# Half-width start of layer 0, and layer 1's PE schedule reordered with a borrowed PSUM bank and a deferred last group

A Trainium2 kernel in raw Bass, reviewed for correctness before it was run.

## The reference

~~~python
import numpy as np
import jax
import jax.numpy as jnp
def _softmax(x, axis=-1):
    return jax.nn.softmax(x, axis=axis)
def _gelu(x):
    return jax.nn.gelu(x, approximate=True)
def _silu(x):
    return jax.nn.silu(x)
def _sigmoid(x):
    return jax.nn.sigmoid(x)
def _layernorm(x, axis=-1, eps=1e-05):
    m = jnp.mean(x, axis=axis, keepdims=True)
    v = jnp.var(x, axis=axis, keepdims=True)
    return (x - m) / jnp.sqrt(v + eps)
def _scatter_add(tgt, idx, src, axis=0):
    return tgt.at[idx].add(src)
def _segment_sum(src, seg, n):
    return jax.ops.segment_sum(src, seg, n)
kernel_name = 'mk_cond_resid_d2_seqx_r4_1578d0'
def setup_inputs(seed: int=0):
    np.random.seed(seed)
    _w = jnp.asarray
    def _rec_inputs():
        import jax
        import jax.numpy as jnp
        _rk = jax.random.key(seed)
        x = 7.22e-05 + 1 * jax.random.normal(jax.random.fold_in(_rk, 1), (8, 256, 1024), jnp.float32)
        _lenS = 256 - jax.random.randint(jax.random.fold_in(_rk, 7), (8,), 0, max(1, 256 // 4) + 1, jnp.int32)
        _lenS2 = 256 - jax.random.randint(jax.random.fold_in(_rk, 8), (8,), 0, max(1, 256 // 4) + 1, jnp.int32)
        condB_coeff = 0.00219231 + 0.0100837 * jax.random.normal(jax.random.fold_in(_rk, 11), (8,), jnp.float32)
        itok_B_0_23 = jax.random.randint(jax.random.fold_in(_rk, 13), (8,), 0, 24, jnp.int32)
        _validS = jnp.arange(256)[None, :] < _lenS[:, None]
        _validS2 = jnp.arange(256)[None, :] < _lenS2[:, None]
        _causal = jnp.tril(jnp.ones((256, 256), dtype=bool))
        mask_Bx4096x4096_ik1 = jnp.where(jnp.ones((8, 1024, 1024), dtype=bool), 1, 0).astype(jnp.int32)
        return (x, condB_coeff, itok_B_0_23, mask_Bx4096x4096_ik1)
    x, condB_coeff, itok_B_0_23, mask_Bx4096x4096_ik1 = _rec_inputs()
    def _L0_cond_setup():
        import jax, jax.numpy as jnp
        import numpy as np
        B, S, D_IN, D_OUT = (4, 128, 1024, 1024)
        key = jax.random.key(seed)
        k1, k2, k3, k4, k5 = jax.random.split(key, 5)
        hidden_states = jax.random.normal(k1, (B, S, D_IN), dtype=jnp.float32)
        W = jax.random.normal(k2, (D_OUT, D_IN), dtype=jnp.float32) * 0.02
        b = jax.random.normal(k3, (D_OUT,), dtype=jnp.float32) * 0.02
        coeff = jax.random.normal(k4, (B,), dtype=jnp.float32) * 0.01
        mask = jax.random.randint(k5, (B, D_IN, D_OUT), 0, 2, dtype=jnp.int32)
        return {'hidden_states': hidden_states, 'W': W, 'b': b, 'coeff': coeff, 'mask': mask}
    _L0_cond_all = _L0_cond_setup()
    _L0_cond_in = {k: v for k, v in _L0_cond_all.items() if k in ('W', 'b')}
    del _L0_cond_all
    def _L1_cond_setup():
        import jax, jax.numpy as jnp
        import numpy as np
        R = 16
        ALPHA = 32
        SCALING = ALPHA / R
        SLOTS = 32
        IN_F = 1024
        OUT_F = 1024
        B, T = (8, 256)
        key = jax.random.key(seed)
        k1, k2, k3, k4, k5, k6 = jax.random.split(key, 6)
        x = jax.random.normal(k1, (B, T, IN_F), dtype=jnp.float32)
        adapter_mapping = jax.random.randint(k2, (B,), 0, SLOTS, dtype=jnp.int32)
        W = jax.random.normal(k3, (OUT_F, IN_F), dtype=jnp.float32) * 0.02
        b = jax.random.normal(k4, (OUT_F,), dtype=jnp.float32) * 0.02
        lora_As = jax.random.normal(k5, (SLOTS, IN_F, R), dtype=jnp.float32) * 0.02
        lora_Bs = jax.random.normal(k6, (SLOTS, R, OUT_F), dtype=jnp.float32) * 0.02
        return {'x': x, 'adapter_mapping': adapter_mapping, 'W': W, 'b': b, 'lora_As': lora_As, 'lora_Bs': lora_Bs}
    _L1_cond_all = _L1_cond_setup()
    _L1_cond_in = {k: v for k, v in _L1_cond_all.items() if k in ('W', 'b', 'lora_As', 'lora_Bs')}
    del _L1_cond_all
    return {'x': x, 'condB_coeff': condB_coeff, 'itok_B_0_23': itok_B_0_23, 'mask_Bx4096x4096_ik1': mask_Bx4096x4096_ik1, 'L0_cond_W': _L0_cond_in['W'], 'L0_cond_b': _L0_cond_in['b'], 'L1_cond_W': _L1_cond_in['W'], 'L1_cond_b': _L1_cond_in['b'], 'L1_cond_lora_As': _L1_cond_in['lora_As'], 'L1_cond_lora_Bs': _L1_cond_in['lora_Bs']}
def reference(x, condB_coeff, itok_B_0_23, mask_Bx4096x4096_ik1, L0_cond_W, L0_cond_b, L1_cond_W, L1_cond_b, L1_cond_lora_As, L1_cond_lora_Bs):
    import jax
    import jax.numpy as jnp
    def _L0_cond_ref(hidden_states, W, b, coeff, mask):
        import jax, jax.numpy as jnp
        import numpy as np
        B, S, D_IN, D_OUT = (4, 128, 1024, 1024)
        output = jnp.einsum('bsi,oi->bso', hidden_states, W) + b
        sign = (2 * mask - 1).astype(hidden_states.dtype)
        diff = jnp.einsum('bsi,bio->bso', hidden_states, sign)
        return output + diff * coeff[:, None, None]
    def _L1_cond_ref(x, adapter_mapping, W, b, lora_As, lora_Bs):
        import jax, jax.numpy as jnp
        import numpy as np
        R = 16
        ALPHA = 32
        SCALING = ALPHA / R
        SLOTS = 32
        IN_F = 1024
        OUT_F = 1024
        B, T = (8, 256)
        base_out = jnp.einsum('bti,oi->bto', x, W) + b
        A = lora_As[adapter_mapping]
        Bm = lora_Bs[adapter_mapping]
        lora_h = jnp.einsum('bti,bir->btr', x, A)
        lora_out = jnp.einsum('btr,bro->bto', lora_h, Bm)
        return base_out + lora_out * SCALING
    x = x + _L0_cond_ref(x, L0_cond_W, L0_cond_b, condB_coeff, mask_Bx4096x4096_ik1)
    x = x + _L1_cond_ref(x, itok_B_0_23, L1_cond_W, L1_cond_b, L1_cond_lora_As, L1_cond_lora_Bs)
    return x
_drawn_inputs = setup_inputs
def setup_inputs(seed=0):
    import zlib
    import numpy as np
    out = dict(_drawn_inputs(seed))
    spreads = {}
    factors = {'L0_cond_b': 3.411, 'L1_cond_b': 4.716}
    for name, (base, spread) in spreads.items():
        noise = np.random.default_rng([zlib.crc32(name.encode()), seed]).standard_normal(out[name].shape)
        drawn = base * np.exp(spread * noise) if base else spread * noise
        out[name] = jnp.asarray(drawn.astype(out[name].dtype))
    for name, factor in factors.items():
        out[name] = (out[name] * factor).astype(out[name].dtype)
    return out
~~~

## The kernel before

This version passed the check below.

~~~python
from contextlib import ExitStack
import concourse.bass as bass
from concourse import mybir
ALU = mybir.AluOpType
ACT = mybir.ActivationFunctionType
F32 = mybir.dt.float32
F32R = mybir.dt.float32r
I32 = mybir.dt.int32
P = 128
BANK = 512
RING = 4
SCALING = 2.0
def cond_residual_two_layers(nc, x, coeff, slot_ids, mask, w0, b0, w1, b1, lora_a, lora_b, out):
    NB, _, KT, T = x.shape
    D = KT * P
    SLOTS, _, _, R = lora_a.shape
    ST = T // P
    PAIR = BANK // T
    XG = KT // PAIR
    NG = 3
    EDGES = (0, 352, 696, R + D)
    LR = 4 * R
    KS = LR + 2
    assert PAIR == 2 and ST == 2 and XG == 4 and LR == 64 and KT == 2 * RING and NB > 2
    with ExitStack() as ctx:
        def sb(name, shape, dt):
            return ctx.enter_context(nc.sbuf_tensor(name, shape, dt))
        def sem(name):
            return ctx.enter_context(nc.semaphore(name))
        ident = sb("ident", [P, P], F32)
        coeff_all = sb("coeff_all", [P, NB], F32)
        coeff_two = sb("coeff_two", [P, NB], F32)
        coeff_neg = sb("coeff_neg", [P, NB], F32)
        ids = sb("ids", [1, NB], I32)
        b0_cols = sb("b0_cols", [P, KT], F32)
        w0_t = sb("w0_t", [P, KT, D], F32)
        w1_hi = sb("w1_hi", [P, KT, R + D], F32R)
        w1_lo = sb("w1_lo", [P, KT, R + D], F32R)
        ring = sb("ring", [P, RING, D], I32)
        sums = ring[:].bitcast(F32)
        wc_hi = sb("wc_hi", [P, RING, D], F32R)
        wc_lo = sb("wc_lo", [P, RING, D], F32R)
        x_raw = sb("x_raw", [P, KT, T], F32)
        x_two = sb("x_two", [P, KT, 2, T], F32R)
        y_two = sb("y_two", [P, 2, 2, KT, T], F32R)
        a_raw = sb("a_raw", [P, KT, R], F32)
        b_raw = sb("b_raw", [P, D], F32)
        b_stack = sb("b_stack", [P, D], F32R)
        h_rows = sb("h_rows", [P, ST, KS], F32R)
        h_stack = sb("h_stack", [KS, T], F32R)
        z_rows = sb("z_rows", [P, ST, D], F32)
        y_ps = [ctx.enter_context(nc.psum_tensor(f"y_ps{j}", [P, BANK], F32)) for j in range(XG)]
        z_ps = [ctx.enter_context(nc.psum_tensor(f"z_ps{j}", [P, BANK], F32)) for j in range(NG)]
        t_ps = ctx.enter_context(nc.psum_tensor("t_ps", [P, BANK], F32))
        coeff_in = sem("coeff_in")
        b0_in = sem("b0_in")
        ids_in = sem("ids_in")
        b1_in = sem("b1_in")
        x_in = [sem(f"x_in{g}") for g in range(XG)]
        w0_in = [sem(f"w0_in{k}") for k in range(KT)]
        ring_in = [sem(f"ring_in{j}") for j in range(RING)]
        lora_in = sem("lora_in")
        z_out = [sem(f"z_out{s}") for s in range(ST)]
        ident_zero = sem("ident_zero")
        ident_done = sem("ident_done")
        coeff_done = sem("coeff_done")
        table_used = sem("table_used")
        ones_done = sem("ones_done")
        w0_diag = sem("w0_diag")
        w1_diag = sem("w1_diag")
        b1_done = sem("b1_done")
        lora_hi_done = sem("lora_hi_done")
        lora_lo_done = sem("lora_lo_done")
        w1_hi_done = sem("w1_hi_done")
        w1_lo_done = sem("w1_lo_done")
        x_hi_done = sem("x_hi_done")
        x_lo_done = sem("x_lo_done")
        sum_done = sem("sum_done")
        wc_hi_done = sem("wc_hi_done")
        wc_lo_done = sem("wc_lo_done")
        block_used = sem("block_used")
        y_full = sem("y_full")
        y_hi_done = sem("y_hi_done")
        y_lo_done = sem("y_lo_done")
        h_full = sem("h_full")
        h_hi_done = sem("h_hi_done")
        h_lo_done = sem("h_lo_done")
        ht_ps = sem("ht_ps")
        h_stacked = sem("h_stacked")
        z_full = sem("z_full")
        z_done = sem("z_done")
        out_v = out.rearrange("b (s p) n -> b s p n", p=P)
        mask_v = mask.rearrange("b (k p) o -> b k p o", p=P)
        def mask_entry(b, k):
            return KT * b + k + (KT if b > 0 else 0)
        def w1_entry(k):
            return KT + k
        def need(eng, s, n):
            if n > 0:
                eng.wait_ge(s, n)
        def ring_filled(eng, e):
            eng.wait_ge(ring_in[e % RING], 16 * (e // RING + 1))
        def block_read(eng, b, k):
            if k < 0:
                b, k = b - 1, k + KT
            if b < 0:
                return
            if k == KT - 1:
                eng.wait_ge(y_full, XG * (b + 1))
            else:
                eng.wait_ge(block_used, (KT - 1) * b + k + 1)
        block = ctx.enter_context(nc.Block())
        @block.sync
        def _(sp):
            def ring_free(e):
                e -= RING
                if e < 0:
                    return
                if e < KT:
                    sp.wait_ge(wc_lo_done, e + 1)
                elif e < 2 * KT:
                    sp.wait_ge(w1_lo_done, e - KT + 1)
                else:
                    sp.wait_ge(wc_lo_done, e - KT + 1)
            def load_mask(b, k):
                e = mask_entry(b, k)
                ring_free(e)
                sp.dma_start(ring[:, e % RING, :], mask_v[b, k]).then_inc(ring_in[e % RING], 16)
            def load_w1(k):
                e = w1_entry(k)
                ring_free(e)
                sp.dma_start(sums[:, e % RING, :], w1[k]).then_inc(ring_in[e % RING], 16)
            def load_w0(k):
                sp.dma_start(w0_t[:, k, :], w0[k]).then_inc(w0_in[k], 16)
            def load_x(b, g):
                need(sp, x_lo_done, XG * (b - 1) + g + 1)
                sp.dma_start(x_raw[:, PAIR * g:PAIR * (g + 1), :],
                             x[b, :, PAIR * g:PAIR * (g + 1), :]).then_inc(x_in[g], 16)
            def load_lora(b):
                slot = sp.value_load(ids[0:1, b:b + 1], min_val=0, max_val=SLOTS - 1)
                need(sp, lora_lo_done, 2 * b)
                sp.dma_start(a_raw[:], lora_a[bass.ds(slot, 1)].rearrange("a p k r -> (a p) k r")).then_inc(lora_in, 16)
                for j in range(4):
                    sp.dma_start(b_raw[j * R:(j + 1) * R, :],
                                 lora_b[bass.ds(slot, 1)].rearrange("a r o -> (a r) o")).then_inc(lora_in, 16)
            for k in range(KT):
                load_w0(k)
                load_mask(0, k)
                if k % PAIR == 0:
                    load_x(0, k // PAIR)
            sp.wait_ge(ids_in, 16)
            load_lora(0)
            for k in range(KT):
                load_w1(k)
            for b in range(1, NB):
                for g in range(XG):
                    load_x(b, g)
                for k in range(RING):
                    load_mask(b, k)
                load_lora(b)
                for k in range(RING, KT):
                    load_mask(b, k)
        @block.gpsimd
        def _(pool):
            pool.memset(ident[:], 0.0).then_inc(ident_zero, 1)
            pool.wait_ge(ident_zero, 1)
            pool.affine_select(ident[:], ident[:], compare_op=ALU.not_equal, fill=1.0, base=0,
                               pattern=[[-1, P]], channel_multiplier=1).then_inc(ident_done, 1)
            pool.wait_ge(ident_done, 1)
            pool.wait_ge(coeff_in, 16)
            pool.tensor_scalar(coeff_two[:], coeff_all[:], 2.0, None, ALU.mult).then_inc(coeff_done, 1)
            pool.tensor_scalar(coeff_neg[:], coeff_all[:], -1.0, None, ALU.mult).then_inc(coeff_done, 1)
            for k in range(KT):
                pool.wait_ge(w0_in[k], 16)
                blk = w0_t[:, k, k * P:(k + 1) * P]
                pool.tensor_tensor(blk, blk, ident[:], ALU.add).then_inc(w0_diag, 1)
            def lora_low(b):
                pool.wait_ge(lora_hi_done, 2 * (b + 1))
                pool.tensor_tensor(w1_lo[:, :, 0:R], a_raw[:], w1_hi[:, :, 0:R].bitcast(F32),
                                   ALU.subtract).then_inc(lora_lo_done, 1)
                pool.wait_ge(lora_lo_done, 2 * b + 1)
                pool.tensor_tensor(b_stack[2 * R:LR, :], b_raw[2 * R:LR, :],
                                   b_stack[2 * R:LR, :].bitcast(F32), ALU.subtract).then_inc(lora_lo_done, 1)
            pool.wait_ge(w0_diag, KT)
            pool.wait_ge(b1_in, 32)
            pool.tensor_copy(b_stack[LR:KS, :], b_raw[LR:KS, :]).then_inc(b1_done, 1)
            pool.wait_ge(b1_done, 1)
            pool.tensor_tensor(b_stack[LR:KS, :], b_raw[LR:KS, :], b_stack[LR:KS, :].bitcast(F32),
                               ALU.subtract).then_inc(b1_done, 1)
            pool.wait_ge(b1_done, 2)
            pool.tensor_copy(b_stack[LR:LR + 1, :], b_raw[LR:LR + 1, :]).then_inc(b1_done, 1)
            pool.wait_ge(b1_done, 3)
            for k in range(KT):
                e = w1_entry(k)
                ring_filled(pool, e)
                blk = sums[:, e % RING, k * P:(k + 1) * P]
                pool.tensor_tensor(blk, blk, ident[:], ALU.add).then_inc(w1_diag, 1)
            for b in range(NB):
                lora_low(b)
        @block.tensor
        def _(pe):
            def warm_up(n):
                for _ in range(n):
                    pe.transpose(t_ps[:, 0:P], ident[:], ident[:])
            def layer0_high(b, k):
                pe.wait_ge(x_lo_done, XG * b + k // PAIR + 1)
                pe.wait_ge(wc_hi_done, KT * b + k + 1)
                for o in range(KT):
                    if k == 0 and o % PAIR == 0:
                        need(pe, y_lo_done, KT * (b - 1) + o + PAIR)
                    ys = y_ps[o // PAIR][:, (o % PAIR) * T:(o % PAIR + 1) * T]
                    w = wc_hi[:, k % RING, o * P:(o + 1) * P]
                    for n in range(2):
                        pe.matmul(ys, w, x_two[:, k, n, :], start=(k == 0 and o % PAIR == 0 and n == 0),
                                  stop=False, skip_group_check=True)
            def layer0_low(b, k):
                pe.wait_ge(wc_lo_done, KT * b + k + 1)
                for o in range(KT):
                    ys = y_ps[o // PAIR][:, (o % PAIR) * T:(o % PAIR + 1) * T]
                    w = wc_lo[:, k % RING, o * P:(o + 1) * P]
                    ins = pe.matmul(ys, w, x_two[:, k, 0, :], start=False, stop=(k == KT - 1), skip_group_check=True)
                    if k == KT - 1 and o % PAIR == PAIR - 1:
                        ins.then_inc(y_full, 1)
                if k < KT - 1:
                    ins.then_inc(block_used, 1)
            def layer0(b):
                for k in range(KT):
                    layer0_high(b, k)
                    layer0_low(b, k)
            def layer1_group(b, s, g, ks=range(KT)):
                if ks[0] == 0:
                    need(pe, z_done, NG * (ST * b + s - 1) + g + 1)
                    if b == 0 and s == 0 and g == 0:
                        pe.wait_ge(w1_lo_done, KT)
                    if s == 0 and g == 0:
                        pe.wait_ge(lora_lo_done, 2 * (b + 1))
                y_hi, y_lo = y_two[:, b % 2, 0], y_two[:, b % 2, 1]
                for k in ks:
                    if s == 0 and g == 0:
                        pe.wait_ge(y_lo_done, KT * b + k + 1)
                    for n, (ys, w) in enumerate(((y_hi, w1_hi), (y_hi, w1_lo), (y_lo, w1_hi))):
                        ins = pe.matmul(z_ps[g][:, 0:EDGES[g + 1] - EDGES[g]], ys[:, k, s * P:(s + 1) * P],
                                        w[:, k, EDGES[g]:EDGES[g + 1]],
                                        start=(k == 0 and n == 0), stop=(g == 0 and k == KT - 1 and n == 2),
                                        skip_group_check=True)
                if g == 0 and ks[-1] == KT - 1:
                    ins.then_inc(h_full, 1)
            def turn_h(b, s):
                if b == 0 and s == 0:
                    pe.wait_ge(ones_done, 1)
                pe.wait_ge(h_hi_done, 2 * (ST * b + s + 1))
                pe.wait_ge(h_lo_done, 2 * (ST * b + s + 1))
                need(pe, h_stacked, ST * b + s)
                pe.transpose(t_ps[0:KS, 0:P], h_rows[:, s, :].bitcast(F32), ident[:]).then_inc(ht_ps, 1)
            def close_group(b, s, g):
                lo = R if g == 0 else 0
                if b == 0 and s == 0 and g == 0:
                    pe.wait_ge(b1_done, 3)
                if g == 0:
                    pe.wait_ge(h_stacked, ST * b + s + 1)
                pe.matmul(z_ps[g][:, lo:EDGES[g + 1] - EDGES[g]], h_stack[0:KS, s * P:(s + 1) * P],
                          b_stack[0:KS, EDGES[g] + lo - R:EDGES[g + 1] - R],
                          start=False, stop=True, skip_group_check=True).then_inc(z_full, 1)
            def layer1(b):
                for s in range(ST):
                    layer1_group(b, s, 0)
                    layer1_group(b, s, 1, range(KT // 2))
                    turn_h(b, s)
                    layer1_group(b, s, 1, range(KT // 2, KT))
                    close_group(b, s, 0)
                    close_group(b, s, 1)
                    layer1_group(b, s, 2)
                    close_group(b, s, 2)
            pe.wait_ge(ident_done, 1)
            warm_up(30)
            for b in range(NB):
                layer0(b)
                layer1(b)
        @block.scalar
        def _(act):
            def weights_high(b, k):
                act.wait_ge(sum_done, KT * b + k + 1)
                block_read(act, b, k - RING)
                act.activation(wc_hi[:, k % RING, :], sums[:, mask_entry(b, k) % RING, :], ACT.Identity,
                               bias=coeff_neg[:, b:b + 1]).then_inc(wc_hi_done, 1)
            def w1_high(k):
                e = w1_entry(k)
                ring_filled(act, e)
                act.wait_ge(w1_diag, k + 1)
                act.activation(w1_hi[:, k, R:R + D], sums[:, e % RING, :], ACT.Copy).then_inc(w1_hi_done, 1)
            def x_high(b, g):
                act.wait_ge(x_in[g], 16 * (b + 1))
                if b > 0:
                    block_read(act, b - 1, PAIR * g + PAIR - 1)
                act.activation(x_two[:, PAIR * g:PAIR * (g + 1), 0, :], x_raw[:, PAIR * g:PAIR * (g + 1), :],
                               ACT.Copy).then_inc(x_hi_done, 1)
            def y_high(b, g):
                act.wait_ge(y_full, XG * b + g + 1)
                for o in range(PAIR * g, PAIR * (g + 1)):
                    act.activation(y_two[:, b % 2, 0, o, :], y_ps[g][:, (o % PAIR) * T:(o % PAIR + 1) * T],
                                   ACT.Identity, bias=b0_cols[:, o:o + 1]).then_inc(y_hi_done, 1)
            def h_high(b, s):
                act.wait_ge(h_full, ST * b + s + 1)
                for n in (0, 2):
                    act.activation(h_rows[:, s, n * R:(n + 1) * R], z_ps[0][:, 0:R], ACT.Copy,
                                   scale=SCALING).then_inc(h_hi_done, 1)
            def h_copy(b, s):
                act.wait_ge(ht_ps, ST * b + s + 1)
                act.activation(h_stack[:, s * P:(s + 1) * P], t_ps[0:KS, 0:P], ACT.Copy).then_inc(h_stacked, 1)
            def z_copy(b, s, g):
                act.wait_ge(z_full, NG * (ST * b + s) + g + 1)
                if g == 0:
                    need(act, z_out[s], 16 * b)
                lo = R if g == 0 else 0
                act.activation(z_rows[:, s, EDGES[g] + lo - R:EDGES[g + 1] - R],
                               z_ps[g][:, lo:EDGES[g + 1] - EDGES[g]], ACT.Copy).then_inc(z_done, 1)
            def store(b, s, g0=0, g1=NG):
                act.wait_ge(z_done, NG * (ST * b + s) + g1)
                lo, hi = max(EDGES[g0] - R, 0), EDGES[g1] - R
                act.dma_start(out_v[b, s][:, lo:hi], z_rows[:, s, lo:hi]).then_inc(z_out[s], 16)
            def lora_high(b):
                act.wait_ge(lora_in, 16 * 5 * (b + 1))
                need(act, z_full, NG * ST * b)
                act.activation(w1_hi[:, :, 0:R], a_raw[:], ACT.Copy).then_inc(lora_hi_done, 1)
                act.activation(b_stack[0:LR, :], b_raw[0:LR, :], ACT.Copy).then_inc(lora_hi_done, 1)
            act.dma_start(coeff_all[:], coeff).then_inc(coeff_in, 16)
            act.dma_start(ids[:], slot_ids).then_inc(ids_in, 16)
            act.dma_start(b0_cols[:], b0).then_inc(b0_in, 16)
            for j in range(2):
                act.dma_start(b_raw[LR + j:LR + j + 1, :], b1).then_inc(b1_in, 16)
            act.wait_ge(ones_done, 1)
            act.activation(h_rows[:, 0, 0:2], h_rows[:, 0, LR:KS].bitcast(F32), ACT.Identity).then_inc(table_used, 1)
            act.wait_ge(table_used, 1)
            act.wait_ge(coeff_done, 2)
            for k in range(KT):
                if k % PAIR == 0:
                    x_high(0, k // PAIR)
                weights_high(0, k)
            for k in range(RING):
                w1_high(k)
            lora_high(0)
            act.wait_ge(b0_in, 16)
            for g in range(XG):
                y_high(0, g)
            for k in range(RING, KT):
                w1_high(k)
            for b in range(1, NB):
                a = b - 1
                h_high(a, 0)
                x_high(b, 0)
                x_high(b, 1)
                h_copy(a, 0)
                x_high(b, 2)
                x_high(b, 3)
                weights_high(b, 0)
                z_copy(a, 0, 0)
                z_copy(a, 0, 1)
                weights_high(b, 1)
                z_copy(a, 0, 2)
                store(a, 0)
                h_high(a, 1)
                weights_high(b, 2)
                h_copy(a, 1)
                weights_high(b, 3)
                z_copy(a, 1, 0)
                z_copy(a, 1, 1)
                z_copy(a, 1, 2)
                store(a, 1)
                lora_high(b)
                for k in range(RING, KT):
                    weights_high(b, k)
                for g in range(XG):
                    y_high(b, g)
            a = NB - 1
            for s in range(ST):
                h_high(a, s)
                h_copy(a, s)
                z_copy(a, s, 0)
                z_copy(a, s, 1)
                store(a, s, 0, 2)
                z_copy(a, s, 2)
                store(a, s, 2, 3)
            for s in range(ST):
                act.wait_ge(z_out[s], 16 * (NB + 1))
        @block.vector
        def _(dve):
            def weights_sum(b, k):
                e = mask_entry(b, k)
                ring_filled(dve, e)
                if b == 0:
                    dve.wait_ge(w0_diag, k + 1)
                dve.scalar_tensor_tensor(out=sums[:, e % RING, :], in0=ring[:, e % RING, :],
                                         scalar=coeff_two[:, b:b + 1], in1=w0_t[:, k, :],
                                         op0=ALU.mult, op1=ALU.add).then_inc(sum_done, 1)
            def weights_low(b, k):
                dve.wait_ge(wc_hi_done, KT * b + k + 1)
                dve.wait_ge(sum_done, KT * b + k + 1)
                dve.scalar_tensor_tensor(out=wc_lo[:, k % RING, :], in0=sums[:, mask_entry(b, k) % RING, :],
                                         scalar=coeff_neg[:, b:b + 1], in1=wc_hi[:, k % RING, :].bitcast(F32),
                                         op0=ALU.add, op1=ALU.subtract).then_inc(wc_lo_done, 1)
            def step(b, k):
                if k < KT - 1:
                    weights_sum(b, k + 1)
                weights_low(b, k)
            def w1_low(k):
                dve.wait_ge(w1_hi_done, k + 1)
                dve.tensor_tensor(w1_lo[:, k, R:R + D], sums[:, w1_entry(k) % RING, :],
                                  w1_hi[:, k, R:R + D].bitcast(F32), ALU.subtract).then_inc(w1_lo_done, 1)
            def x_low(b, g):
                dve.wait_ge(x_hi_done, XG * b + g + 1)
                dve.tensor_tensor(x_two[:, PAIR * g:PAIR * (g + 1), 1, :], x_raw[:, PAIR * g:PAIR * (g + 1), :],
                                  x_two[:, PAIR * g:PAIR * (g + 1), 0, :].bitcast(F32),
                                  ALU.subtract).then_inc(x_lo_done, 1)
            def y_low(b, g):
                dve.wait_ge(y_hi_done, KT * b + PAIR * (g + 1))
                for o in range(PAIR * g, PAIR * (g + 1)):
                    dve.scalar_tensor_tensor(out=y_two[:, b % 2, 1, o, :],
                                             in0=y_ps[g][:, (o % PAIR) * T:(o % PAIR + 1) * T],
                                             scalar=b0_cols[:, o:o + 1], in1=y_two[:, b % 2, 0, o, :].bitcast(F32),
                                             op0=ALU.add, op1=ALU.subtract).then_inc(y_lo_done, 1)
            def h_low(b, s):
                dve.wait_ge(h_hi_done, 2 * (ST * b + s + 1))
                for n in (1, 3):
                    dve.scalar_tensor_tensor(out=h_rows[:, s, n * R:(n + 1) * R], in0=z_ps[0][:, 0:R], scalar=SCALING,
                                             in1=h_rows[:, s, 0:R].bitcast(F32),
                                             op0=ALU.mult, op1=ALU.subtract).then_inc(h_lo_done, 1)
            dve.memset(h_rows[:, :, LR:KS].bitcast(F32), 1.0).then_inc(ones_done, 1)
            dve.wait_ge(coeff_done, 2)
            weights_sum(0, 0)
            x_low(0, 0)
            for k in range(KT - 1):
                step(0, k)
                if k % PAIR == 0 and k < KT - PAIR:
                    x_low(0, k // PAIR + 1)
            weights_low(0, KT - 1)
            for k in range(RING):
                w1_low(k)
            dve.wait_ge(b0_in, 16)
            for g in range(XG):
                y_low(0, g)
            for k in range(RING, KT):
                w1_low(k)
            for b in range(1, NB):
                a = b - 1
                h_low(a, 0)
                x_low(b, 0)
                x_low(b, 1)
                x_low(b, 2)
                x_low(b, 3)
                weights_sum(b, 0)
                step(b, 0)
                step(b, 1)
                h_low(a, 1)
                for k in range(2, KT):
                    step(b, k)
                for g in range(XG):
                    y_low(b, g)
            for s in range(ST):
                h_low(NB - 1, s)
def kernel(x, condB_coeff, itok_B_0_23, mask_Bx4096x4096_ik1, L0_cond_W, L0_cond_b, L1_cond_W, L1_cond_b,
           L1_cond_lora_As, L1_cond_lora_Bs):
    import numpy as np
    import concourse.bacc as bacc
    from concourse.bass_utils import run_bass_kernel_spmd
    nc = bacc.Bacc("TRN2", target_bir_lowering=False, num_devices=1, dynamic_dma_scratch_size=1024)
    x, w0, w1, la = (np.asarray(a) for a in (x, L0_cond_W, L1_cond_W, L1_cond_lora_As))
    NB, T, D = x.shape
    KT = D // P
    given = {"x": x.reshape(NB, T, KT, P).transpose(0, 3, 2, 1),
             "coeff": np.broadcast_to(np.asarray(condB_coeff), (P, NB)),
             "slot_ids": np.asarray(itok_B_0_23).reshape(1, NB), "mask": mask_Bx4096x4096_ik1,
             "w0": w0.T.reshape(KT, P, D), "b0": np.asarray(L0_cond_b).reshape(KT, P).T,
             "w1": w1.T.reshape(KT, P, D), "b1": np.asarray(L1_cond_b).reshape(1, D),
             "lora_a": la.reshape(la.shape[0], KT, P, la.shape[2]).transpose(0, 2, 1, 3), "lora_b": L1_cond_lora_Bs}
    arrays, args = {}, []
    for name, a in given.items():
        a = np.ascontiguousarray(a)
        arrays[f"in_{name}"] = a
        args.append(nc.dram_tensor(f"in_{name}", a.shape, mybir.dt.from_np(a.dtype), kind="ExternalInput").ap())
    args.append(nc.dram_tensor("out", (NB, T, D), F32, kind="ExternalOutput").ap())
    cond_residual_two_layers(nc, *args)
    result = run_bass_kernel_spmd(nc, [arrays], core_ids=[0])
    return result.results[0]["out"]
~~~

## The change

The change shortens the start-up and the seams between the two layers. Batch 0's combined weights are summed and split in 512-column halves, and its block 0 is also loaded in halves, so the PE can begin after half a block. Layer 1 of batch 0 takes w1 blocks as they arrive. It runs the first products of row tile 1 in the free bank `y_ps[XG - 1]` while the ACT and DVE prepare `h`. Each batch's last group, (s=1, g=2), is put off until after the next batch's layer 0, so the PE has work while `y` is evacuated.

~~~diff
--- before.py
+++ after.py
@@ -20,8 +20,10 @@
     NG = 3
     EDGES = (0, 352, 696, R + D)
     LR = 4 * R
     KS = LR + 2
+    HALF = D // 2
+    HT = KT // 2
     assert PAIR == 2 and ST == 2 and XG == 4 and LR == 64 and KT == 2 * RING and NB > 2
     with ExitStack() as ctx:
         def sb(name, shape, dt):
             return ctx.enter_context(nc.sbuf_tensor(name, shape, dt))
@@ -55,8 +57,10 @@
         coeff_in = sem("coeff_in")
         b0_in = sem("b0_in")
         ids_in = sem("ids_in")
         b1_in = sem("b1_in")
+        w0_first = sem("w0_first")
+        mask_first = sem("mask_first")
         x_in = [sem(f"x_in{g}") for g in range(XG)]
         w0_in = [sem(f"w0_in{k}") for k in range(KT)]
         ring_in = [sem(f"ring_in{j}") for j in range(RING)]
         lora_in = sem("lora_in")
@@ -99,8 +103,10 @@
             if n > 0:
                 eng.wait_ge(s, n)
         def ring_filled(eng, e):
             eng.wait_ge(ring_in[e % RING], 16 * (e // RING + 1))
+        def parts(b, k, h=1):
+            return 2 * k + h + 1 if b == 0 else KT * (b + 1) + k + 1
         def block_read(eng, b, k):
             if k < 0:
                 b, k = b - 1, k + KT
             if b < 0:
@@ -108,21 +114,23 @@
             if k == KT - 1:
                 eng.wait_ge(y_full, XG * (b + 1))
             else:
                 eng.wait_ge(block_used, (KT - 1) * b + k + 1)
+        def z_bank(b, s, g):
+            return y_ps[XG - 1] if (b, s, g) == (0, 1, 0) else z_ps[g]
         block = ctx.enter_context(nc.Block())
         @block.sync
         def _(sp):
             def ring_free(e):
                 e -= RING
                 if e < 0:
                     return
                 if e < KT:
-                    sp.wait_ge(wc_lo_done, e + 1)
+                    sp.wait_ge(wc_lo_done, parts(0, e))
                 elif e < 2 * KT:
                     sp.wait_ge(w1_lo_done, e - KT + 1)
                 else:
-                    sp.wait_ge(wc_lo_done, e - KT + 1)
+                    sp.wait_ge(wc_lo_done, parts(1, e - 2 * KT))
             def load_mask(b, k):
                 e = mask_entry(b, k)
                 ring_free(e)
                 sp.dma_start(ring[:, e % RING, :], mask_v[b, k]).then_inc(ring_in[e % RING], 16)
@@ -142,16 +150,22 @@
                 sp.dma_start(a_raw[:], lora_a[bass.ds(slot, 1)].rearrange("a p k r -> (a p) k r")).then_inc(lora_in, 16)
                 for j in range(4):
                     sp.dma_start(b_raw[j * R:(j + 1) * R, :],
                                  lora_b[bass.ds(slot, 1)].rearrange("a r o -> (a r) o")).then_inc(lora_in, 16)
-            for k in range(KT):
+            sp.dma_start(w0_t[:, 0, 0:HALF], w0[0, :, 0:HALF]).then_inc(w0_first, 16)
+            sp.dma_start(ring[:, 0, 0:HALF], mask_v[0, 0][:, 0:HALF]).then_inc(mask_first, 16)
+            sp.dma_start(w0_t[:, 0, HALF:D], w0[0, :, HALF:D]).then_inc(w0_in[0], 16)
+            sp.dma_start(ring[:, 0, HALF:D], mask_v[0, 0][:, HALF:D]).then_inc(ring_in[0], 16)
+            for k in range(1, KT):
                 load_w0(k)
                 load_mask(0, k)
-                if k % PAIR == 0:
-                    load_x(0, k // PAIR)
+                if k % PAIR == 1 and k < KT - 1:
+                    load_x(0, k // PAIR + 1)
+            for k in range(RING):
+                load_w1(k)
             sp.wait_ge(ids_in, 16)
             load_lora(0)
-            for k in range(KT):
+            for k in range(RING, KT):
                 load_w1(k)
             for b in range(1, NB):
                 for g in range(XG):
                     load_x(b, g)
@@ -170,9 +184,9 @@
             pool.wait_ge(coeff_in, 16)
             pool.tensor_scalar(coeff_two[:], coeff_all[:], 2.0, None, ALU.mult).then_inc(coeff_done, 1)
             pool.tensor_scalar(coeff_neg[:], coeff_all[:], -1.0, None, ALU.mult).then_inc(coeff_done, 1)
             for k in range(KT):
-                pool.wait_ge(w0_in[k], 16)
+                pool.wait_ge(w0_first if k == 0 else w0_in[k], 16)
                 blk = w0_t[:, k, k * P:(k + 1) * P]
                 pool.tensor_tensor(blk, blk, ident[:], ALU.add).then_inc(w0_diag, 1)
             def lora_low(b):
                 pool.wait_ge(lora_hi_done, 2 * (b + 1))
@@ -203,20 +217,28 @@
                 for _ in range(n):
                     pe.transpose(t_ps[:, 0:P], ident[:], ident[:])
             def layer0_high(b, k):
                 pe.wait_ge(x_lo_done, XG * b + k // PAIR + 1)
-                pe.wait_ge(wc_hi_done, KT * b + k + 1)
+                if b > 0:
+                    pe.wait_ge(wc_hi_done, parts(b, k))
                 for o in range(KT):
+                    if b == 0 and o % HT == 0:
+                        pe.wait_ge(wc_hi_done, parts(b, k, o // HT))
                     if k == 0 and o % PAIR == 0:
                         need(pe, y_lo_done, KT * (b - 1) + o + PAIR)
+                    if b == 1 and k == 0 and o == KT - PAIR:
+                        pe.wait_ge(z_done, NG + 1)
                     ys = y_ps[o // PAIR][:, (o % PAIR) * T:(o % PAIR + 1) * T]
                     w = wc_hi[:, k % RING, o * P:(o + 1) * P]
                     for n in range(2):
                         pe.matmul(ys, w, x_two[:, k, n, :], start=(k == 0 and o % PAIR == 0 and n == 0),
                                   stop=False, skip_group_check=True)
             def layer0_low(b, k):
-                pe.wait_ge(wc_lo_done, KT * b + k + 1)
+                if b > 0:
+                    pe.wait_ge(wc_lo_done, parts(b, k))
                 for o in range(KT):
+                    if b == 0 and o % HT == 0:
+                        pe.wait_ge(wc_lo_done, parts(b, k, o // HT))
                     ys = y_ps[o // PAIR][:, (o % PAIR) * T:(o % PAIR + 1) * T]
                     w = wc_lo[:, k % RING, o * P:(o + 1) * P]
                     ins = pe.matmul(ys, w, x_two[:, k, 0, :], start=False, stop=(k == KT - 1), skip_group_check=True)
                     if k == KT - 1 and o % PAIR == PAIR - 1:
@@ -226,26 +248,33 @@
             def layer0(b):
                 for k in range(KT):
                     layer0_high(b, k)
                     layer0_low(b, k)
+            def products(b, s, g, k):
+                y_hi, y_lo = y_two[:, b % 2, 0], y_two[:, b % 2, 1]
+                for n, (ys, w) in enumerate(((y_hi, w1_hi), (y_hi, w1_lo), (y_lo, w1_hi))):
+                    ins = pe.matmul(z_bank(b, s, g)[:, 0:EDGES[g + 1] - EDGES[g]], ys[:, k, s * P:(s + 1) * P],
+                                    w[:, k, EDGES[g]:EDGES[g + 1]],
+                                    start=(k == 0 and n == 0), stop=(g == 0 and k == KT - 1 and n == 2),
+                                    skip_group_check=True)
+                if g == 0 and k == KT - 1:
+                    ins.then_inc(h_full, 1)
+            def layer1_first():
+                pe.wait_ge(lora_lo_done, 1)
+                for k in range(KT):
+                    pe.wait_ge(w1_lo_done, k + 1)
+                    pe.wait_ge(y_lo_done, k + 1)
+                    for g in range(NG):
+                        products(0, 0, g, k)
             def layer1_group(b, s, g, ks=range(KT)):
                 if ks[0] == 0:
                     need(pe, z_done, NG * (ST * b + s - 1) + g + 1)
-                    if b == 0 and s == 0 and g == 0:
-                        pe.wait_ge(w1_lo_done, KT)
                     if s == 0 and g == 0:
-                        pe.wait_ge(lora_lo_done, 2 * (b + 1))
-                y_hi, y_lo = y_two[:, b % 2, 0], y_two[:, b % 2, 1]
+                        pe.wait_ge(lora_lo_done, 2 * b + 1)
                 for k in ks:
                     if s == 0 and g == 0:
                         pe.wait_ge(y_lo_done, KT * b + k + 1)
-                    for n, (ys, w) in enumerate(((y_hi, w1_hi), (y_hi, w1_lo), (y_lo, w1_hi))):
-                        ins = pe.matmul(z_ps[g][:, 0:EDGES[g + 1] - EDGES[g]], ys[:, k, s * P:(s + 1) * P],
-                                        w[:, k, EDGES[g]:EDGES[g + 1]],
-                                        start=(k == 0 and n == 0), stop=(g == 0 and k == KT - 1 and n == 2),
-                                        skip_group_check=True)
-                if g == 0 and ks[-1] == KT - 1:
-                    ins.then_inc(h_full, 1)
+                    products(b, s, g, k)
             def turn_h(b, s):
                 if b == 0 and s == 0:
                     pe.wait_ge(ones_done, 1)
                 pe.wait_ge(h_hi_done, 2 * (ST * b + s + 1))
@@ -257,33 +286,59 @@
                 if b == 0 and s == 0 and g == 0:
                     pe.wait_ge(b1_done, 3)
                 if g == 0:
                     pe.wait_ge(h_stacked, ST * b + s + 1)
-                pe.matmul(z_ps[g][:, lo:EDGES[g + 1] - EDGES[g]], h_stack[0:KS, s * P:(s + 1) * P],
+                    pe.wait_ge(lora_lo_done, 2 * (b + 1))
+                pe.matmul(z_bank(b, s, g)[:, lo:EDGES[g + 1] - EDGES[g]], h_stack[0:KS, s * P:(s + 1) * P],
                           b_stack[0:KS, EDGES[g] + lo - R:EDGES[g + 1] - R],
                           start=False, stop=True, skip_group_check=True).then_inc(z_full, 1)
             def layer1(b):
                 for s in range(ST):
-                    layer1_group(b, s, 0)
-                    layer1_group(b, s, 1, range(KT // 2))
-                    turn_h(b, s)
-                    layer1_group(b, s, 1, range(KT // 2, KT))
-                    close_group(b, s, 0)
-                    close_group(b, s, 1)
-                    layer1_group(b, s, 2)
-                    close_group(b, s, 2)
+                    if b > 0:
+                        layer1_group(b, s, 0)
+                        layer1_group(b, s, 1, range(HT))
+                        turn_h(b, s)
+                        layer1_group(b, s, 1, range(HT, KT))
+                        close_group(b, s, 0)
+                        close_group(b, s, 1)
+                    elif s == 0:
+                        layer1_first()
+                        layer1_group(0, 1, 0, range(HT))
+                        turn_h(0, 0)
+                        layer1_group(0, 1, 0, range(HT, KT))
+                        close_group(0, 0, 0)
+                        close_group(0, 0, 1)
+                    if s == 0 and b > 0:
+                        layer1_group(b, 0, 2)
+                    if s == 0:
+                        close_group(b, 0, 2)
+                    if s == 1 and b == 0:
+                        layer1_group(0, 1, 1, range(HT))
+                        turn_h(0, 1)
+                        layer1_group(0, 1, 1, range(HT, KT))
+                        close_group(0, 1, 0)
+                        close_group(0, 1, 1)
+            def layer1_last(b):
+                layer1_group(b, 1, 2)
+                close_group(b, 1, 2)
             pe.wait_ge(ident_done, 1)
             warm_up(30)
-            for b in range(NB):
+            layer0(0)
+            layer1(0)
+            for b in range(1, NB):
                 layer0(b)
+                layer1_last(b - 1)
                 layer1(b)
+            layer1_last(NB - 1)
         @block.scalar
         def _(act):
             def weights_high(b, k):
-                act.wait_ge(sum_done, KT * b + k + 1)
                 block_read(act, b, k - RING)
-                act.activation(wc_hi[:, k % RING, :], sums[:, mask_entry(b, k) % RING, :], ACT.Identity,
-                               bias=coeff_neg[:, b:b + 1]).then_inc(wc_hi_done, 1)
+                e = mask_entry(b, k)
+                for lo, hi in ((0, HALF), (HALF, D)) if b == 0 else ((0, D),):
+                    act.wait_ge(sum_done, parts(b, k, lo // HALF) if b == 0 else parts(b, k))
+                    act.activation(wc_hi[:, k % RING, lo:hi], sums[:, e % RING, lo:hi], ACT.Identity,
+                                   bias=coeff_neg[:, b:b + 1]).then_inc(wc_hi_done, 1)
             def w1_high(k):
                 e = w1_entry(k)
                 ring_filled(act, e)
                 act.wait_ge(w1_diag, k + 1)
@@ -301,9 +356,9 @@
                                    ACT.Identity, bias=b0_cols[:, o:o + 1]).then_inc(y_hi_done, 1)
             def h_high(b, s):
                 act.wait_ge(h_full, ST * b + s + 1)
                 for n in (0, 2):
-                    act.activation(h_rows[:, s, n * R:(n + 1) * R], z_ps[0][:, 0:R], ACT.Copy,
+                    act.activation(h_rows[:, s, n * R:(n + 1) * R], z_bank(b, s, 0)[:, 0:R], ACT.Copy,
                                    scale=SCALING).then_inc(h_hi_done, 1)
             def h_copy(b, s):
                 act.wait_ge(ht_ps, ST * b + s + 1)
                 act.activation(h_stack[:, s * P:(s + 1) * P], t_ps[0:KS, 0:P], ACT.Copy).then_inc(h_stacked, 1)
@@ -312,19 +367,23 @@
                 if g == 0:
                     need(act, z_out[s], 16 * b)
                 lo = R if g == 0 else 0
                 act.activation(z_rows[:, s, EDGES[g] + lo - R:EDGES[g + 1] - R],
-                               z_ps[g][:, lo:EDGES[g + 1] - EDGES[g]], ACT.Copy).then_inc(z_done, 1)
+                               z_bank(b, s, g)[:, lo:EDGES[g + 1] - EDGES[g]], ACT.Copy).then_inc(z_done, 1)
             def store(b, s, g0=0, g1=NG):
                 act.wait_ge(z_done, NG * (ST * b + s) + g1)
                 lo, hi = max(EDGES[g0] - R, 0), EDGES[g1] - R
                 act.dma_start(out_v[b, s][:, lo:hi], z_rows[:, s, lo:hi]).then_inc(z_out[s], 16)
-            def lora_high(b):
+            def lora_a_high(b):
                 act.wait_ge(lora_in, 16 * 5 * (b + 1))
+                if b > 0:
+                    act.wait_ge(z_full, NG * (ST * b - 1) + 1)
+                act.activation(w1_hi[:, :, 0:R], a_raw[:], ACT.Copy).then_inc(lora_hi_done, 1)
+            def lora_b_high(b):
                 need(act, z_full, NG * ST * b)
-                act.activation(w1_hi[:, :, 0:R], a_raw[:], ACT.Copy).then_inc(lora_hi_done, 1)
                 act.activation(b_stack[0:LR, :], b_raw[0:LR, :], ACT.Copy).then_inc(lora_hi_done, 1)
             act.dma_start(coeff_all[:], coeff).then_inc(coeff_in, 16)
+            act.dma_start(x_raw[:, 0:PAIR, :], x[0, :, 0:PAIR, :]).then_inc(x_in[0], 16)
             act.dma_start(ids[:], slot_ids).then_inc(ids_in, 16)
             act.dma_start(b0_cols[:], b0).then_inc(b0_in, 16)
             for j in range(2):
                 act.dma_start(b_raw[LR + j:LR + j + 1, :], b1).then_inc(b1_in, 16)
@@ -335,69 +394,78 @@
             for k in range(KT):
                 if k % PAIR == 0:
                     x_high(0, k // PAIR)
                 weights_high(0, k)
-            for k in range(RING):
-                w1_high(k)
-            lora_high(0)
+            w1_high(0)
+            w1_high(1)
+            lora_a_high(0)
             act.wait_ge(b0_in, 16)
             for g in range(XG):
                 y_high(0, g)
-            for k in range(RING, KT):
+            for k in range(2, KT):
                 w1_high(k)
-            for b in range(1, NB):
+            lora_b_high(0)
+            for b in range(1, NB + 1):
                 a = b - 1
+                if a > 0:
+                    for g in range(XG):
+                        y_high(a, g)
+                if b < NB:
+                    for g in range(XG):
+                        x_high(b, g)
+                if a > 0:
+                    z_copy(a - 1, 1, 2)
+                    store(a - 1, 1)
+                    lora_b_high(a)
                 h_high(a, 0)
-                x_high(b, 0)
-                x_high(b, 1)
                 h_copy(a, 0)
-                x_high(b, 2)
-                x_high(b, 3)
-                weights_high(b, 0)
+                if b < NB:
+                    weights_high(b, 0)
                 z_copy(a, 0, 0)
                 z_copy(a, 0, 1)
-                weights_high(b, 1)
+                if b < NB:
+                    weights_high(b, 1)
+                    weights_high(b, 2)
                 z_copy(a, 0, 2)
                 store(a, 0)
                 h_high(a, 1)
-                weights_high(b, 2)
+                if b < NB:
+                    weights_high(b, 3)
                 h_copy(a, 1)
-                weights_high(b, 3)
                 z_copy(a, 1, 0)
                 z_copy(a, 1, 1)
-                z_copy(a, 1, 2)
-                store(a, 1)
-                lora_high(b)
-                for k in range(RING, KT):
-                    weights_high(b, k)
-                for g in range(XG):
-                    y_high(b, g)
-            a = NB - 1
+                if b < NB:
+                    lora_a_high(b)
+                    for k in range(RING, KT):
+                        weights_high(b, k)
+            store(NB - 1, 1, 0, 2)
+            z_copy(NB - 1, 1, 2)
+            store(NB - 1, 1, 2, 3)
             for s in range(ST):
-                h_high(a, s)
-                h_copy(a, s)
-                z_copy(a, s, 0)
-                z_copy(a, s, 1)
-                store(a, s, 0, 2)
-                z_copy(a, s, 2)
-                store(a, s, 2, 3)
-            for s in range(ST):
-                act.wait_ge(z_out[s], 16 * (NB + 1))
+                act.wait_ge(z_out[s], 16 * (NB + s))
         @block.vector
         def _(dve):
-            def weights_sum(b, k):
+            def weights_sum(b, k, h=None):
                 e = mask_entry(b, k)
-                ring_filled(dve, e)
-                if b == 0:
+                lo, hi = (0, D) if h is None else (HALF * h, HALF * (h + 1))
+                if (b, k, h) == (0, 0, 0):
+                    dve.wait_ge(mask_first, 16)
+                else:
+                    ring_filled(dve, e)
+                if b == 0 and k // HT == h:
                     dve.wait_ge(w0_diag, k + 1)
-                dve.scalar_tensor_tensor(out=sums[:, e % RING, :], in0=ring[:, e % RING, :],
-                                         scalar=coeff_two[:, b:b + 1], in1=w0_t[:, k, :],
+                elif b == 0:
+                    dve.wait_ge(w0_in[k], 16)
+                dve.scalar_tensor_tensor(out=sums[:, e % RING, lo:hi], in0=ring[:, e % RING, lo:hi],
+                                         scalar=coeff_two[:, b:b + 1], in1=w0_t[:, k, lo:hi],
                                          op0=ALU.mult, op1=ALU.add).then_inc(sum_done, 1)
-            def weights_low(b, k):
-                dve.wait_ge(wc_hi_done, KT * b + k + 1)
-                dve.wait_ge(sum_done, KT * b + k + 1)
-                dve.scalar_tensor_tensor(out=wc_lo[:, k % RING, :], in0=sums[:, mask_entry(b, k) % RING, :],
-                                         scalar=coeff_neg[:, b:b + 1], in1=wc_hi[:, k % RING, :].bitcast(F32),
+            def weights_low(b, k, h=None):
+                lo, hi = (0, D) if h is None else (HALF * h, HALF * (h + 1))
+                n = parts(b, k) if h is None else parts(b, k, h)
+                dve.wait_ge(wc_hi_done, n)
+                dve.wait_ge(sum_done, n)
+                dve.scalar_tensor_tensor(out=wc_lo[:, k % RING, lo:hi], in0=sums[:, mask_entry(b, k) % RING, lo:hi],
+                                         scalar=coeff_neg[:, b:b + 1], in1=wc_hi[:, k % RING, lo:hi].bitcast(F32),
                                          op0=ALU.add, op1=ALU.subtract).then_inc(wc_lo_done, 1)
             def step(b, k):
                 if k < KT - 1:
                     weights_sum(b, k + 1)
@@ -420,42 +488,44 @@
                                              op0=ALU.add, op1=ALU.subtract).then_inc(y_lo_done, 1)
             def h_low(b, s):
                 dve.wait_ge(h_hi_done, 2 * (ST * b + s + 1))
                 for n in (1, 3):
-                    dve.scalar_tensor_tensor(out=h_rows[:, s, n * R:(n + 1) * R], in0=z_ps[0][:, 0:R], scalar=SCALING,
+                    dve.scalar_tensor_tensor(out=h_rows[:, s, n * R:(n + 1) * R], in0=z_bank(b, s, 0)[:, 0:R], scalar=SCALING,
                                              in1=h_rows[:, s, 0:R].bitcast(F32),
                                              op0=ALU.mult, op1=ALU.subtract).then_inc(h_lo_done, 1)
             dve.memset(h_rows[:, :, LR:KS].bitcast(F32), 1.0).then_inc(ones_done, 1)
             dve.wait_ge(coeff_done, 2)
-            weights_sum(0, 0)
-            x_low(0, 0)
-            for k in range(KT - 1):
-                step(0, k)
-                if k % PAIR == 0 and k < KT - PAIR:
-                    x_low(0, k // PAIR + 1)
-            weights_low(0, KT - 1)
-            for k in range(RING):
-                w1_low(k)
+            for k in range(KT):
+                weights_sum(0, k, 0)
+                if k % PAIR == 0:
+                    x_low(0, k // PAIR)
+                weights_sum(0, k, 1)
+                weights_low(0, k, 0)
+                weights_low(0, k, 1)
+            w1_low(0)
+            w1_low(1)
             dve.wait_ge(b0_in, 16)
             for g in range(XG):
                 y_low(0, g)
-            for k in range(RING, KT):
+            for k in range(2, KT):
                 w1_low(k)
             for b in range(1, NB):
                 a = b - 1
+                if a > 0:
+                    for g in range(XG):
+                        y_low(a, g)
+                for g in range(XG):
+                    x_low(b, g)
                 h_low(a, 0)
-                x_low(b, 0)
-                x_low(b, 1)
-                x_low(b, 2)
-                x_low(b, 3)
                 weights_sum(b, 0)
                 step(b, 0)
                 step(b, 1)
+                step(b, 2)
                 h_low(a, 1)
-                for k in range(2, KT):
+                for k in range(3, KT):
                     step(b, k)
-                for g in range(XG):
-                    y_low(b, g)
+            for g in range(XG):
+                y_low(NB - 1, g)
             for s in range(ST):
                 h_low(NB - 1, s)
 def kernel(x, condB_coeff, itok_B_0_23, mask_Bx4096x4096_ik1, L0_cond_W, L0_cond_b, L1_cond_W, L1_cond_b,
            L1_cond_lora_As, L1_cond_lora_Bs):
~~~

## The check

The check is the build for the chip, then a run in the instruction-level simulator with its race detector on. The run must end, and the outputs must be finite and agree with the reference within bounds. The ways it can end:

A. it passes
B. a data race: two accesses to the same memory (SBUF, PSUM or DRAM) that nothing orders, a PSUM bank conflict among them
C. a semaphore race: a wait that different increments can meet, or an increment or clear that is not ordered with a wait and can change what the wait sees
D. deadlock or hang: instructions wait on each other for ever, whether the build finds the cycle, the simulator stops, or the run times out
E. NaN or inf turns up in an output or on the way
F. wrong values: finite, but they differ from the reference by more than the check allows
G. a read of memory that was never written or still holds another tile's data, or an access out of bounds
H. the build refuses the kernel: no space, an operand or instruction that the hardware rules do not allow, or a check of the builder such as low-precision accumulation
I. the chip stops the program with an error

## The review, before the run

Values used: KT=8, NG=3, ST=2, XG=4, HT=4, RING=4, NB=8.

**Half-width counts, safe.** `parts(0,k,h)` is 2k+h+1, and DVE and ACT increment `sum_done`, `wc_hi_done` and `wc_lo_done` in the order (k,0), (k,1). For b≥1 it gives 8(b+1)+k+1, which continues from 16. In `ring_free`, `parts(1, e - 2 * KT)` equals e+1, which matches every batch from 1 on.

**First tiles, safe.** The diagonal of block k lies in half `k // HT`, and that half waits on `w0_diag`. The other half waits on `w0_in[k]`. For k=0 the halves use `w0_first`/`mask_first`, then `w0_in[0]`/`ring_in[0]`. `x_in[0]` is raised by ACT, then by SP only after `x_lo_done`, so its increments are ordered.

**LoRA buffers, safe.** `lora_hi_done` rises in the order a0, b0, a1, b1 and so on. `lora_a_high(b)` waits for `z_full` ≥ 6b-2, the close of (b-1,1,0), the last reader of `w1_hi[:, :, 0:R]`. `lora_b_high(b)` waits for 6b. `close_group` now holds the `2 * (b + 1)` wait that protects `b_stack`.

**Order of closes, safe.** The order stays (s,g) = 00, 01, 02, 10, 11, 12 with `layer1_last`, so the `z_full` and `z_done` numbering holds.

**Borrowed bank, data side safe.** `y_ps[3]` is written for (0,1,0) only after `layer1_first` has waited for `y_lo_done` ≥ 8. Layer 0 of batch 1 takes it back behind `pe.wait_ge(z_done, NG + 1)`, and the fourth `z_copy` is exactly (0,1,0).

**Borrowed bank, waits: the least trusted place.** In `layer1(0)` with s=0 the PE runs this order:
- `layer1_first()`
- `layer1_group(0, 1, 0, range(HT))`
- `turn_h(0, 0)`
- `layer1_group(0, 1, 0, range(HT, KT))`
- `close_group(0, 0, 0)`

The first half of group (0,1,0) has `ks[0] == 0`, so it executes `need(pe, z_done, NG * (ST * b + s - 1) + g + 1)`. With b=0, s=1, g=0 this is 3·(0+1−1)+0+1 = 1. `need` skips only n ≤ 0, so the PE waits for `z_done` ≥ 1.

`z_done` is raised only in `z_copy`, and the first call is `z_copy(0, 0, 0)`. Tracing back what that needs:
- It waits for `z_full` ≥ 1, which comes from `close_group(0, 0, 0)`. That is later on the same PE stream.
- ACT does not even reach it. After `h_high(0, 0)`, `h_copy(0, 0)` waits for `ht_ps` ≥ 1, which comes from `turn_h(0, 0)`. That also lies behind the blocked PE wait.

The cycle is therefore PE `z_done` ≥ 1 → ACT `z_copy(0,0,0)` → ACT `h_copy(0,0)` → PE `turn_h(0,0)`, which is behind the first wait. Waits hold an engine's stream in program order, so nothing can pass.

The old wait protected `z_ps[0]` against the earlier tile's evacuation. In the old order, `close_group(0,0,0)` came before the next tile's group 0. The new order swaps the two. The borrowed bank makes the wait unnecessary for (0,1,0), but the line does not exempt that case. The Trainium skill's page on debugging hangs lists an unsatisfiable set of semaphore waits as a first cause at kernel level.

**Anything earlier?** Up to this point every wait can be met. `layer1_first` waits for `lora_lo_done` ≥ 1, which needs `lora_b_high(0)`, placed after `w1_high(7)`. This is late, but it does not depend on the PE's layer 1. SP's `load_w1(4..7)` needs only `w1_lo_done` ≥ 1..4. No unordered access was found before the stall, and buffer sizes and operand kinds are unchanged.

Chances: A 2%, B 2%, C 1%, D 92%, E 0%, F 1%, G 1%, H 1%, I 0%.
Forecast: D.

## The result

The version deadlocked.

~~~text
DeadlockException: Deadlock detected!
simulate(): machine quiescent with 42 timeline(s) still parked — deadlock:
  core 0 I-148: parked on SemWait { wait: SyncWait { sync_type: semaphore, id: 141, ant_name: Some("wc_lo_done"), wait_mode: sem_ge_imm, wait_value: Some(17), wait_reg: None }, receive_overhead_ns: 0 }
  core 0 I-3836: parked on SemWait { wait: SyncWait { sync_type: semaphore, id: 149, ant_name: Some("ht_ps"), wait_mode: sem_ge_imm, wait_value: Some(1), wait_reg: None }, receive_overhead_ns: 8 }
  core 0 I-3838: parked on DeviceAcquire { device: Engine { engine: Activation, component: WAIT_STAGE }, role: OTHER, parts: DeviceParts { mask: 65535, mode: 0 } }
  core 0 I-4570: parked on SemWait { wait: SyncWait { sync_type: semaphore, id: 140, ant_name: Some("wc_hi_done"), wait_mode: sem_ge_imm, wait_value: Some(17), wait_reg: None }, receive_overhead_ns: 11 }
  core 0 I-469: parked on SemWait { wait: SyncWait { sync_type: semaphore, id: 133, ant_name: Some("lora_hi_done"), wait_mode: sem_ge_imm, wait_value: Some(4), wait_reg: None }, receive_overhead_ns: 35 }
  core 0 I-471: parked on DeviceAcquire { device: Engine { engine: Pool, component: WAIT_STAGE }, role: OTHER, parts: DeviceParts { mask: 65535, mode: 0 } }
  core 0 I-473: parked on DeviceAcquire { device: Engine { engine: Pool, component: WAIT_STAGE }, role: OTHER, parts: DeviceParts { mask: 65535, mode: 0 } }
  core 0 I-475: parked on DeviceAcquire { device: Engine { engine: Pool, component: WAIT_STAGE }, role: OTHER, parts: DeviceParts { mask: 65535, mode: 0 } }
  core 0 I-477: parked on DeviceAcquire { device: Engine { engine: Pool, component: WAIT_STAGE }, role: OTHER, parts: DeviceParts { mask: 65535, mode: 0 } }
  core 0 I-479: parked on DeviceAcquire { device: Engine { engine: Pool, component: WAIT_STAGE }, role: OTHER, parts: DeviceParts { mask: 65535, mode: 0 } }
  core 0 I-481: parked on DeviceAcquire { device: Engine { engine: Pool, component: WAIT_STAGE }, role: OTHER, parts: DeviceParts { mask: 65535, mode: 0 } }
  core 0 I-483: parked on DeviceAcquire { device: Engine { engine: Pool, component: WAIT_STAGE }, role: OTHER, parts: DeviceParts { mask: 65535, mode: 0 } }
  core 0 I-485: parked on DeviceAcquire { device: Engine { engine: Pool, component: WAIT_STAGE }, role: OTHER, parts: DeviceParts { mask: 65535, mode: 0 } }
  core 0 I-493: parked on DeviceAcquire { device: Engine { engine: Pool, component: ISSUE_QUEUE }, role: OTHER, parts: DeviceParts { mask: 65535, mode: 0 } }
  core 0 I-851: parked on Devic
~~~

## The repair

A later version passed the same check. Against the failing version:

~~~diff
--- before.py
+++ after.py
@@ -267,7 +267,8 @@
                         products(0, 0, g, k)
             def layer1_group(b, s, g, ks=range(KT)):
                 if ks[0] == 0:
-                    need(pe, z_done, NG * (ST * b + s - 1) + g + 1)
+                    if (b, s, g) != (0, 1, 0):
+                        need(pe, z_done, NG * (ST * b + s - 1) + g + 1)
                     if s == 0 and g == 0:
                         pe.wait_ge(lora_lo_done, 2 * b + 1)
                 for k in ks:
~~~

## Why

**The fault.** Batch 0 now starts row tile 1's group 0 before row tile 0's group 0 is closed, but the wait at the head of `layer1_group` still assumes the old order. In `layer1(0)` with s=0 the PE runs:

1. `layer1_first()`
2. `layer1_group(0, 1, 0, range(HT))`
3. `turn_h(0, 0)`
4. `layer1_group(0, 1, 0, range(HT, KT))`
5. `close_group(0, 0, 0)`

In step 2, `ks[0]` is 0, so the PE meets `need(pe, z_done, NG * (ST * b + s - 1) + g + 1)`. With b=0, s=1, g=0 this is 3·(0+1−1)+0+1 = 1, and `need` skips only n ≤ 0. The PE therefore waits for `z_done` ≥ 1.

**The cycle.** Only `z_copy` raises `z_done`. In the ACT's trip b=1 (a=0) the order is `h_high(a, 0)`, `h_copy(a, 0)`, `weights_high(b, 0)`, `z_copy(a, 0, 0)`. `h_copy(0, 0)` waits for `ht_ps` ≥ 1, which `turn_h(0, 0)` raises in PE step 3, behind the blocked step 2. `z_copy(0, 0, 0)` would also need `z_full` ≥ 1 from PE step 5. PE waits for ACT, and ACT waits for PE.

**The message.** Each parked wait that can be read fits this point:

- `ht_ps` ≥ 1 is the ACT in `h_copy(0, 0)`. It has passed `h_high(0, 0)`, so `h_full` was raised and the PE had issued the last group-0 products of `layer1_first`.
- `wc_hi_done` ≥ 17 is the DVE in `weights_low(1, 0)`. Batch 0's halves give 16, and the 17th comes from `weights_high(1, 0)`, which follows the stuck `h_copy`.
- `wc_lo_done` ≥ 17 is `ring_free` for `load_mask(1, 4)`: e = 20, less RING is 16, and `parts(1, 0)` is 17. It waits for that same DVE step.
- `lora_hi_done` ≥ 4 is the Pool in `lora_low(1)`. It needs `lora_a_high(1)` and `lora_b_high(1)`, both later on the ACT.

The last three follow from the stalled PE and ACT. The `DeviceAcquire` lines for the ACT's and Pool's wait stage and for the Pool's issue queue fit instructions queued behind those waits.

**The repair.** The only change is the guard `if (b, s, g) != (0, 1, 0):` around the `need`. It cures the fault, because the removed wait protected nothing in that case. `z_bank` sends (0,1,0) to `y_ps[XG - 1]`, so the group does not touch `z_ps[0]`, whose evacuation the wait guards.

The borrowed bank is free by then. `layer1_first` has waited for `y_lo_done` ≥ 8, and `y_low` itself runs after `y_hi_done`, so both readers of the bank are finished. Its return to layer 0 is guarded by `pe.wait_ge(z_done, NG + 1)`, which was already there.

The other calls keep a wait that can be met. Group (0,1,1) waits for 2, after `close_group(0, 0, 1)`. Group (0,1,2) waits for 3, after `close_group(b, 0, 2)`. For b > 0, group (b,1,0) comes after all three closes of tile 0. The rest of the change is untouched, and the repaired version passed.

**Not settled.** The printed message is cut off before any line that shows the PE's own `z_done` wait. That link rests on the code and on the one-line repair.

## On a chip

On a chip this would hang too, since the cycle lies in the kernel's own waits and program order: the PE cannot reach `turn_h(0, 0)` and the ACT cannot reach `z_copy(0, 0, 0)`. The Trainium skill's page on debugging hangs names an unsatisfiable set of semaphore waits as a cause of kernel hangs; no chip run is shown.

## The review in hindsight

The review was right in both letter and place. The deciding step was to put numbers into the wait at its new position, "With b=0, s=1, g=0 this is 3·(0+1−1)+0+1 = 1", and then follow `z_done` back to `z_copy(0, 0, 0)`, `h_copy(0, 0)` and `turn_h(0, 0)`. The ACT's parked wait on `ht_ps` ≥ 1 is the link it predicted.

It also said why the wait had become useless: "The borrowed bank makes the wait unnecessary for (0,1,0), but the line does not exempt that case." The repair adds exactly that exemption. Its finding that the borrowed bank was safe on the data side agrees with the repaired version passing. No real flaw shows.

## What to carry to other kernels

When work on one engine is moved ahead of an older tile's closing step, recompute every wait inside the moved work and check that each awaited increment does not depend on something now later in the same stream. When a buffer is redirected to another bank, go through the waits that guarded the old bank as well as the accesses: such a wait may now guard nothing and still block. Evaluate skip conditions such as `n > 0` for the first trips too; here the special case lay in batch 0.
